# A change to a kernel

A Trainium2 kernel in Tile. Each change is traced through the code before it is run; then its result is given, and at the end why.

## The inputs

From the reference program:

~~~python
kernel_name = 'mk_adj_ffn_d2_adj_256_032f1b'
~~~

The reference program's inputs, by name, type and shape:

~~~text
x: float32 [128, 64, 256]
adj: int32 [128, 64, 64]
L0_gnn_W: float32 [256, 256]
L0_gnn_a: float32 [512, 1]
L0_ffn_router_w: float32 [8, 256]
L0_ffn_w1: float32 [8, 256, 256]
L0_ffn_b1: float32 [8, 256]
L0_ffn_w2: float32 [8, 256, 256]
L0_ffn_b2: float32 [8, 256]
L1_gnn_W: float32 [256, 256]
L1_gnn_a: float32 [512, 1]
L1_ffn_Wg: float32 [256, 8]
L1_ffn_bg: float32 [8]
L1_ffn_bias: float32 [8]
L1_ffn_W1: float32 [8, 256, 512]
L1_ffn_b1: float32 [8, 512]
L1_ffn_W2: float32 [8, 512, 256]
L1_ffn_b2: float32 [8, 256]
~~~

## The kernel

This version passes the check below.

~~~python
from contextlib import ExitStack
import concourse.bass as bass
import concourse.tile as tile
from concourse import mybir
from concourse.masks import make_identity, make_upper_triangular
from concourse._compat import with_exitstack
F32 = mybir.dt.float32
I32 = mybir.dt.int32
AF = mybir.ActivationFunctionType
ALU = mybir.AluOpType
AX = mybir.AxisListType
SP = mybir.EngineType.SP
ORDERED = {SP, mybir.EngineType.PE, mybir.EngineType.DVE, mybir.EngineType.Activation}
P = 128
NG = 64
D = 256
KD = D // P
E = 8
TT = 4
TB = TT * P
NEG_BIG = 9000000000000000.0
LN_EPS = 1e-5
ALPHA = 0.2
SL = 256
ST = SL // P
ROW = [D + 2, D + 4]
META = D
@with_exitstack
def adj_ffn_kernel(
    ctx: ExitStack,
    tc: tile.TileContext,
    x: bass.AP,
    adj: bass.AP,
    gnn_w: list,
    gnn_a: list,
    router: list,
    w1: list,
    b1: list,
    w2: list,
    b2: list,
    bg: bass.AP,
    gbias: bass.AP,
    out: bass.AP,
):
    nc = tc.nc
    N = x.shape[0]
    NT = N // P
    NB = N // TB
    CUT = NB // 2 + 1
    CAP = N + 2 * SL
    SB = 2 * TB // SL
    FIRST = 3
    LAG = 2
    SF = SB * LAG + E - 1
    KS = (2 * LAG + 2) * SB // 2
    HC = [w.shape[2] // P for w in w1]
    O2 = [KD * h * P for h in HC]
    OB2 = [o + h * D for o, h in zip(O2, HC)]
    OB1 = [o + D for o in OB2]
    WC = [o + h for o, h in zip(OB1, HC)]
    const = ctx.enter_context(tc.tile_pool(name="const", bufs=1))
    work = ctx.enter_context(tc.tile_pool(name="work", bufs=3))
    small = ctx.enter_context(tc.tile_pool(name="small", bufs=2))
    slot = ctx.enter_context(tc.tile_pool(name="slot", bufs=2))
    ps_c = ctx.enter_context(tc.tile_pool(name="ps_c", bufs=2, space=bass.MemoryType.PSUM))
    ps_s = ctx.enter_context(tc.tile_pool(name="ps_s", bufs=1, space=bass.MemoryType.PSUM))
    x_t = x.rearrange("(b t p) d -> b p t d", t=TT, p=P)
    adj_t = adj.rearrange("(b t p) j -> b p t j", t=TT, p=P)
    out_t = out.rearrange("(b t p) d -> b p t d", t=TT, p=P)
    def dram(name, shape):
        return nc.dram_tensor(name, shape, F32, kind="Internal").ap()
    lists = [dram(f"lists{l}", (E * CAP + E * SL, ROW[l])) for l in range(2)]
    bcat = [dram(f"bcat{l}", (E, P, D + HC[l])) for l in range(2)]
    mid = dram("mid", (N, D))
    res = [dram(f"res{i}", (2 * N, D)) for i in range(2)]
    mid_t = mid.rearrange("(b t p) d -> b p t d", t=TT, p=P)
    res_t = [r.rearrange("(b t p k) d -> b p t (k d)", t=TT, p=P, k=2) for r in res]
    sums_t = [mid_t, out_t]
    def part(b):
        return int(b >= CUT)
    ctx.enter_context(tc.manual_schedule(engines=ORDERED))
    ident = const.tile([P, P], F32, name="ident")
    make_identity(nc, ident)
    imod = const.tile([P, NG], F32, name="imod")
    nc.gpsimd.tensor_tensor(imod, ident[:, 0:NG], ident[:, NG : 2 * NG], ALU.add)
    same = const.tile([P, P], F32, name="same")
    nc.gpsimd.memset(same, 0.0)
    for g in range(2):
        r = slice(g * NG, (g + 1) * NG)
        nc.gpsimd.memset(same[r, r], 1.0)
    nhalf = const.tile([P, TT], F32, name="nhalf")
    nc.gpsimd.memset(nhalf, -0.5)
    before = const.tile([P, P], F32, name="before")
    make_upper_triangular(nc, before, 1.0, diag=False)
    ones = const.tile([P, P], F32, name="ones")
    nc.gpsimd.memset(ones, 1.0)
    order = const.tile([P, E], F32, name="order")
    eidx = const.tile([P, E + 1], F32, name="eidx")
    start = const.tile([P, E], F32, name="start")
    upto = const.tile([P, E, E], F32, name="upto")
    nc.gpsimd.memset(upto, 0.0)
    for e in range(E):
        nc.gpsimd.memset(order[:, e : e + 1], float(E - e))
        nc.gpsimd.memset(eidx[:, e : e + 1], float(e))
        nc.gpsimd.memset(start[:, e : e + 1], float(e * CAP))
        nc.gpsimd.memset(upto[:, e, 0 : e + 1], 1.0)
    nc.gpsimd.memset(eidx[:, E : E + 1], float(E))
    pad = const.tile([P, ST, ROW[1]], F32, name="pad")
    nc.gpsimd.memset(pad, 0.0)
    nc.gpsimd.memset(pad[:, :, META : META + 1], float(2 * N))
    nc.gpsimd.memset(pad[:, :, META + 1 : META + 2], -1.0)
    pT_bd = [const.tile([P, TT, P], F32, name=f"pT_bd{i}") for i in range(3)]
    for t in pT_bd:
        nc.gpsimd.memset(t, 0.0)
    gw, av = [], []
    def load_gw(l):
        gw.append(const.tile([P, KD, D + 2], F32, name=f"gw{l}"))
        av.append(const.tile([P, KD, 2], F32, name=f"av{l}"))
        nc.sync.dma_start(
            out=gw[l][:, :, 0:D], in_=gnn_w[l].rearrange("(k p) f -> p k f", p=P)
        )
        nc.sync.dma_start(out=av[l], in_=gnn_a[l])
    def make_gw(l):
        wt = work.tile([P, KD, D], F32, tag="xt", name=f"wt{l}", bufs=2)
        for o in range(KD):
            pt = ps_c.tile([P, D], F32, tag="a", name=f"pwt{l}_{o}")
            for k in range(KD):
                nc.tensor.transpose(
                    pt[:, k * P : (k + 1) * P], gw[l][:, k, o * P : (o + 1) * P], ident
                )
            nc.scalar.copy(wt[:, o, :], pt)
        for k in range(KD):
            pa = ps_c.tile([P, 2], F32, tag="a", name=f"pa{l}_{k}")
            for o in range(KD):
                nc.tensor.matmul(
                    pa,
                    lhsT=wt[:, o, k * P : (k + 1) * P],
                    rhs=av[l][:, o, :],
                    start=(o == 0),
                    stop=(o == KD - 1),
                )
            nc.scalar.copy(gw[l][:, k, D : D + 2], pa)
    rw = [const.tile([P, KD, E], F32, name=f"rw{l}") for l in range(2)]
    gb2 = const.tile([P, 2, E], F32, name="gb2")
    def load_router():
        for l in range(2):
            nc.sync.dma_start(out=rw[l], in_=router[l].rearrange("(k p) e -> p k e", p=P))
        nc.sync.dma_start(out=gb2[:, 0, :], in_=bg.partition_broadcast(P))
        nc.sync.dma_start(out=gb2[:, 1, :], in_=gbias.partition_broadcast(P))
    def counted(name, shape, pattern, base, mult):
        ti = work.tile(shape, I32, tag="ee", name=f"{name}_i")
        nc.gpsimd.iota(ti, pattern=pattern, base=base, channel_multiplier=mult)
        t = const.tile(shape, F32, name=name)
        nc.vector.tensor_copy(t, ti)
        return t
    def gather_biases(l):
        tb = work.tile([P, E, D + HC[l]], F32, tag="yb", name=f"tb{l}", bufs=2)
        nc.sync.dma_start(
            out=tb[:, :, 0:D],
            in_=b2[l].rearrange("e d -> (e d)").partition_broadcast(P).rearrange(
                "p (e d) -> p e d", e=E
            ),
        )
        nc.sync.dma_start(out=tb[:, :, D : D + HC[l]], in_=b1[l])
        if l == 0:
            nc.vector.tensor_scalar(tb[:, :, 0:D], tb[:, :, 0:D], -2.0, None, ALU.add)
        return tb
    def put_biases(l, tb):
        nc.sync.dma_start(out=bcat[l].rearrange("e p d -> p e d"), in_=tb)
    def ln_stats(xb, name):
        st = small.tile([P, TT, 6], F32, tag="st", name=f"st_{name}")
        mv = small.tile([P, TT, 2], F32, tag="mv", name=f"mv_{name}", bufs=4)
        for t in range(TT):
            nc.vector.bn_stats(st[:, t, :], xb[:, t, :])
            nc.vector.bn_aggr(mv[:, t, :], st[:, t, :])
        ve = small.tile([P, TT], F32, tag="ve", name=f"ve_{name}")
        nc.vector.tensor_scalar(ve, mv[:, :, 1], LN_EPS, None, ALU.add)
        rs = small.tile([P, TT], F32, tag="rs", name=f"rs_{name}", bufs=4)
        nc.gpsimd.tensor_tensor(rs, ve, nhalf, ALU.pow)
        return mv, rs
    def ln_apply(xb, stats, outs, name):
        mv, rs = stats
        nb = small.tile([P, TT], F32, tag="nb", name=f"nb_{name}", bufs=4)
        nc.vector.scalar_tensor_tensor(nb, mv[:, :, 0], -1.0, rs, ALU.mult, ALU.mult)
        for t in range(TT):
            nc.scalar.activation(
                outs(t), xb[:, t, :], AF.Identity, bias=nb[:, t : t + 1], scale=rs[:, t : t + 1]
            )
        return nb
    def transposed(src, tag, ptag, name, both):
        xt = work.tile([P, KD, TB], F32, tag=tag, name=f"xt_{name}", bufs=2)
        for k in range(KD):
            pt = ps_c.tile([P, TB], F32, tag=ptag, name=f"pt_{name}_{k}")
            for t in range(TT):
                nc.tensor.transpose(
                    pt[:, t * P : (t + 1) * P], src[:, t, k * P : (k + 1) * P], ident
                )
            if k % 2 == 0 and not both:
                nc.vector.tensor_copy(xt[:, k, :], pt)
            else:
                nc.scalar.copy(xt[:, k, :], pt)
        return xt
    def attend(l, b, blk):
        name = f"g{l}_{b}"
        xs, yb, ai = blk["in"]
        if l > 0:
            for t in range(TT):
                for k in range(2):
                    nc.vector.scalar_tensor_tensor(
                        xs[:, t, :],
                        yb[:, t, k * D : (k + 1) * D],
                        cs[:, b * TT + t, k : k + 1],
                        xs[:, t, :],
                        ALU.mult,
                        ALU.add,
                    )
        yield
        stats = ln_stats(xs, name)
        m = work.tile([P, TT, NG], F32, tag="cap", name=f"cap_{name}")
        nc.gpsimd.tensor_scalar(m, ai, 0.0, -NEG_BIG, ALU.is_le, ALU.mult)
        yield
        xn = work.tile([P, TT, D], F32, tag="xn", name=f"xn_{name}", bufs=2)
        ln_apply(xs, stats, lambda t: xn[:, t, :], name)
        yield
        xt = transposed(xn, "xt", "a", name, l == 0 and b < FIRST)
        yield
        wh = work.tile([P, TT, D + 2], F32, tag="wh", name=f"wh_{name}")
        for t in range(TT):
            pw = ps_c.tile([P, D + 2], F32, tag="a", name=f"pw_{name}_{t}")
            for k in range(KD):
                nc.tensor.matmul(
                    pw,
                    lhsT=xt[:, k, t * P : (t + 1) * P],
                    rhs=gw[l][:, k, :],
                    start=(k == 0),
                    stop=(k == KD - 1),
                )
            nc.scalar.copy(wh[:, t, :], pw)
        yield
        sm2 = work.tile([P, TT, NG], F32, tag="sm2", name=f"sm2_{name}")
        nc.vector.tensor_tensor(
            sm2,
            imod.unsqueeze(1).to_broadcast([P, TT, NG]),
            wh[:, :, D + 1 : D + 2].to_broadcast([P, TT, NG]),
            ALU.mult,
        )
        yield
        pe = ps_c.tile([P, TT, NG], F32, tag="a", name=f"pe_{name}")
        nc.tensor.matmul(pe, lhsT=same, rhs=sm2, start=True, stop=False)
        nc.tensor.matmul(
            pe,
            lhsT=ident,
            rhs=wh[:, :, D : D + 1].to_broadcast([P, TT, NG]),
            start=False,
            stop=True,
        )
        ee = work.tile([P, TT, NG], F32, tag="ee", name=f"ee_{name}")
        if l == 1:
            nc.scalar.copy(ee, pe)
            nc.vector.scalar_tensor_tensor(ee, ee, ALPHA, ee, ALU.mult, ALU.max)
            nc.vector.tensor_tensor(ee, ee, m, ALU.add)
        else:
            nc.vector.tensor_tensor(ee, pe, m, ALU.add)
        mx = small.tile([P, TT], F32, tag="emx", name=f"emx_{name}")
        nc.vector.tensor_reduce(mx, ee, AX.X, ALU.max, negate=True)
        sm = small.tile([P, TT], F32, tag="esm", name=f"esm_{name}")
        for t in range(TT):
            nc.scalar.activation(
                ee[:, t, :], ee[:, t, :], AF.Exp, bias=mx[:, t : t + 1],
                accum_out=sm[:, t : t + 1],
            )
        yield
        rc = small.tile([P, TT], F32, tag="erc", name=f"erc_{name}")
        nc.vector.reciprocal(rc, sm)
        nc.vector.tensor_tensor(ee, ee, rc.unsqueeze(2).to_broadcast([P, TT, NG]), ALU.mult)
        yield
        pp = ps_c.tile([NG, TT, P], F32, tag="a", name=f"pp_{name}")
        for t in range(TT):
            nc.tensor.transpose(pp[:, t, :], ee[:, t, :], ident)
        pT = pT_bd[(NB * l + b) % 3]
        nc.vector.tensor_copy(pT[0:NG, :, 0:NG], pp[:, :, 0:NG])
        nc.scalar.copy(pT[NG:P, :, NG:P], pp[:, :, NG:P])
        yield
        po, ex = [], []
        for h in range(TT // 2):
            po.append(ps_c.tile([P, 2, D], F32, tag="a", name=f"po_{name}_{h}"))
            for j in range(2):
                nc.tensor.matmul(
                    po[h][:, j, :],
                    lhsT=pT[:, 2 * h + j, :],
                    rhs=wh[:, 2 * h + j, 0:D],
                    start=True,
                    stop=True,
                )
            ex.append(work.tile([P, 2, D], F32, tag="ex", name=f"ex_{name}_{h}"))
            nc.scalar.activation(ex[h], po[h], AF.Exp)
        yield
        xb = work.tile([P, TT, D], F32, tag="xb", name=f"xb_{name}")
        blk["xb"] = xb
        rs = [slice(2 * h, 2 * h + 2) for h in range(TT // 2)]
        for h, r in enumerate(rs):
            nc.vector.scalar_tensor_tensor(xb[:, r, :], po[h], 0.0, xs[:, r, :], ALU.max, ALU.add)
        yield
        for h, r in enumerate(rs):
            nc.vector.scalar_tensor_tensor(
                xb[:, r, :], ex[h], 1.0, xb[:, r, :], ALU.min, ALU.add
            )
    def largest(lg, name):
        mx = small.tile([P, TT], F32, tag="mx", name=f"mx_{name}", bufs=4)
        nc.vector.tensor_reduce(mx, lg, AX.X, ALU.max)
        eq = small.tile([P, TT, E], F32, tag="eq", name=f"eq_{name}")
        nc.vector.tensor_tensor(
            eq, lg, mx.unsqueeze(2).to_broadcast([P, TT, E]), ALU.is_equal
        )
        nc.vector.tensor_tensor(
            eq, eq, order.unsqueeze(1).to_broadcast([P, TT, E]), ALU.mult
        )
        mo = small.tile([P, TT], F32, tag="mo", name=f"mo_{name}", bufs=4)
        nc.vector.tensor_reduce(mo, eq, AX.X, ALU.max)
        oh = small.tile([P, TT, E], F32, tag="oh", name=f"oh_{name}", bufs=4)
        nc.vector.tensor_tensor(
            oh, eq, mo.unsqueeze(2).to_broadcast([P, TT, E]), ALU.is_equal
        )
        return mx, mo, oh
    cs = const.tile([P, NT, 2], F32, name="cs")
    base = [start, start]
    done = [None, None]
    written = [[], []]
    filled = [[], []]
    summed = []
    def unordered(group, ins, keep=()):
        tc.declare_no_dep(
            ins.ins, group=group, keep=[i.ins for i in keep], reason="different rows"
        )
        tc.add_to_no_dep_group(group, ins.ins)
    def route(l, b, blk):
        name = f"r{l}_{b}"
        xb = blk["xb"]
        stats = ln_stats(xb, name)
        yield
        tn = work.tile([P, TT, ROW[1]], F32, tag="tn", name=f"tn_{name}")
        nb = ln_apply(xb, stats, lambda t: tn[:, t, 0:D], name)
        if l == 0:
            rs1 = small.tile([P, TT], F32, tag="rs1", name=f"rs1_{name}")
            nc.vector.tensor_scalar(rs1, stats[1], 1.0, None, ALU.add)
        yield
        tT = transposed(tn, "tT", "r", name, l == 0 and b < FIRST)
        yield
        pl = ps_c.tile([P, TT, E], F32, tag="r", name=f"pl_{name}")
        for t in range(TT):
            for k in range(KD):
                nc.tensor.matmul(
                    pl[:, t, :],
                    lhsT=tT[:, k, t * P : (t + 1) * P],
                    rhs=rw[l][:, k, :],
                    start=(k == 0),
                    stop=(k == KD - 1),
                )
        lg = small.tile([P, TT, E], F32, tag="lg", name=f"lg_{name}")
        if l == 0:
            nc.vector.tensor_copy(lg, pl)
        else:
            nc.vector.tensor_tensor(lg, pl, gb2[:, 0:1, :].to_broadcast([P, TT, E]), ALU.add)
            nc.vector.tensor_tensor(lg, lg, gb2[:, 1:2, :].to_broadcast([P, TT, E]), ALU.add)
        m1, o1, oh1 = largest(lg, f"{name}a")
        if l == 0:
            for t in range(TT):
                nc.scalar.activation(
                    xb[:, t, :], xb[:, t, :], AF.Identity, bias=nb[:, t : t + 1],
                    scale=rs1[:, t : t + 1],
                )
        ins = nc.gpsimd.dma_start(out=sums_t[l][b], in_=xb)
        if l == 1:
            unordered("sums", ins)
            summed.append(ins)
        yield
        l2 = small.tile([P, TT, E], F32, tag="l2", name=f"l2_{name}")
        nc.vector.scalar_tensor_tensor(l2, oh1, -1e30, lg, ALU.mult, ALU.add)
        m2, o2, oh2 = largest(l2, f"{name}b")
        mm = small.tile([P, TT, E], F32, tag="mm", name=f"mm_{name}")
        nc.vector.tensor_tensor(mm, oh1, oh2, ALU.add)
        q = small.tile([P, TT], F32, tag="q", name=f"q_{name}")
        nc.vector.tensor_tensor(q, m2, m1, ALU.subtract)
        yield
        nc.scalar.activation(q, q, AF.Exp)
        yield
        r = slice(b * TT, (b + 1) * TT)
        c1 = small.tile([P, TT], F32, tag="c1", name=f"c1_{name}")
        nc.vector.tensor_scalar(c1, q, 1.0, None, ALU.add)
        nc.vector.tensor_scalar(
            tn[:, :, META + 1 : META + 2], o1.unsqueeze(2), -1.0, float(E), ALU.mult, ALU.add
        )
        if l == 0:
            nc.vector.tensor_copy(tn[:, :, META : META + 1], token2[:, r].unsqueeze(2))
            w1st, w2nd, less = cs[:, r, 0:1], cs[:, r, 1:2], 0.0
        else:
            nc.vector.tensor_copy(tn[:, :, META : META + 1], token[:, r].unsqueeze(2))
            w1st, w2nd, less = tn[:, :, META + 2 : META + 3], tn[:, :, META + 3 : META + 4], 1.0
        nc.vector.reciprocal(w1st, c1.unsqueeze(2))
        nc.vector.scalar_tensor_tensor(
            w2nd, q.unsqueeze(2), less, w1st, ALU.subtract, ALU.mult
        )
        yield
        pn = ps_c.tile([P, 2, TT * E], F32, tag="r", name=f"pn_{name}")
        mf = mm.rearrange("p t e -> p (t e)")
        nc.tensor.matmul(pn[:, 0, :], lhsT=before, rhs=mf, start=True, stop=True)
        nc.tensor.matmul(pn[:, 1, :], lhsT=ones, rhs=mf, start=True, stop=True)
        at = small.tile([P, TT + 1, E], F32, tag="at", name=f"at_{name}", bufs=3)
        nc.vector.tensor_copy(at[:, 0, :], base[l])
        for t in range(TT):
            nc.vector.tensor_tensor(
                at[:, t + 1, :], at[:, t, :], pn[:, 1, t * E : (t + 1) * E], ALU.add
            )
        base[l] = at[:, TT, :]
        ps = small.tile([P, TT, E], F32, tag="ps", name=f"ps_{name}")
        nc.vector.tensor_tensor(
            ps, pn[:, 0, :].rearrange("p (t e) -> p t e", e=E), at[:, 0:TT, :], ALU.add
        )
        pos = small.tile([P, 2, TT], F32, tag="pos", name=f"pos_{name}")
        for k, oh in enumerate((oh1, oh2)):
            nc.vector.tensor_tensor(oh, oh, ps, ALU.mult)
            nc.vector.tensor_reduce(pos[:, k, :], oh, AX.X, ALU.add)
        ix = small.tile([P, 2, TT], I32, tag="ix", name=f"ix_{name}")
        nc.vector.tensor_copy(ix, pos)
        yield
        wr = []
        for t in range(TT):
            for k in range(2):
                ins = nc.gpsimd.indirect_dma_start(
                    out=lists[l],
                    out_offset=bass.IndirectOffsetOnAxis(ap=ix[:, k, t : t + 1], axis=0),
                    in_=tn[:, t, 0 : ROW[l]],
                    in_offset=None,
                )
                unordered(f"lists{l}", ins, keep=filled[l])
                wr.append(ins)
        written[l].append(wr)
        yield
        if b - (CUT if b >= CUT and l == 0 else 0) >= LAG:
            slots.take(l, b, SB, plan(l, f"p{l}_{b}", SB, False))
        if b == NB - 1 or (l == 0 and b == CUT - 1):
            fill_up(l, b)
            slots.take(l, b, SF, plan(l, f"p{l}_{b}r", SF, True), True)
    def fill_up(l, b):
        bi = small.tile([P, E], I32, tag="bi", name=f"bi{l}_{b}")
        nc.vector.tensor_copy(bi, base[l])
        wr = []
        for e in range(E):
            r = nc.values_load(
                bi[0:1, e : e + 1], engines=[SP], min_val=0, max_val=E * CAP - SL,
                skip_runtime_bounds_check_because="a list ends within its room",
            )
            ins = nc.sync.dma_start(
                out=lists[l][bass.ds(r, SL), :].rearrange("(t p) d -> p t d", p=P),
                in_=pad[:, :, 0 : ROW[l]],
            )
            unordered(f"lists{l}", ins)
            wr.append(ins)
        written[l].append(wr)
        filled[l].extend(wr)
    def plan(l, name, n, last):
        if done[l] is None:
            du = small.tile([P, E + 1], F32, tag="du", name=f"du_{name}", bufs=3)
            nc.vector.tensor_scalar(du, eidx, float(CAP // SL), None, ALU.mult)
            done[l] = du
        lf = small.tile([P, E], F32, tag="lf", name=f"lf_{name}")
        nc.vector.scalar_tensor_tensor(lf, done[l][:, 0:E], -float(SL), base[l], ALU.mult, ALU.add)
        gt = small.tile([P, E, KS], F32, tag="gt", name=f"gt_{name}")
        if not last:
            nc.vector.tensor_scalar(lf, lf, float(SL - 1), None, ALU.subtract)
        nc.vector.tensor_tensor(
            gt,
            lf.unsqueeze(2).to_broadcast([P, E, KS]),
            steps.unsqueeze(1).to_broadcast([P, E, KS]),
            ALU.is_gt,
        )
        ns = small.tile([P, E], F32, tag="ns", name=f"ns_{name}")
        nc.vector.tensor_reduce(ns, gt, AX.X, ALU.add)
        cu = small.tile([P, E, E], F32, tag="cu", name=f"cu_{name}")
        nc.vector.tensor_tensor(cu, upto, ns.unsqueeze(1).to_broadcast([P, E, E]), ALU.mult)
        cum = small.tile([P, E], F32, tag="cum", name=f"cum_{name}")
        nc.vector.tensor_reduce(cum, cu, AX.X, ALU.add)
        ge = small.tile([P, SF, E + 1], F32, tag="ge", name=f"ge_{name}")
        nc.vector.tensor_tensor(
            ge[:, 0:n, 0:E],
            cum.unsqueeze(1).to_broadcast([P, n, E]),
            snum[:, 0:n].unsqueeze(2).to_broadcast([P, n, E]),
            ALU.is_le,
        )
        es = small.tile([P, SF], F32, tag="es", name=f"es_{name}", bufs=5)
        nc.vector.tensor_reduce(es[:, 0:n], ge[:, 0:n, 0:E], AX.X, ALU.add)
        pv = small.tile([P, E + 1], F32, tag="pv", name=f"pv_{name}")
        nc.vector.tensor_tensor(pv[:, 0:E], cum, ns, ALU.subtract)
        nc.vector.tensor_scalar(pv[:, E : E + 1], eidx[:, 0:1], float(SB * LAG), None, ALU.add)
        w = small.tile([P, E + 1], F32, tag="w", name=f"w_{name}")
        nc.vector.tensor_tensor(w, done[l], pv, ALU.subtract)
        nc.vector.tensor_tensor(
            ge[:, 0:n, :],
            eidx.unsqueeze(1).to_broadcast([P, n, E + 1]),
            es[:, 0:n].unsqueeze(2).to_broadcast([P, n, E + 1]),
            ALU.is_equal,
        )
        nc.vector.tensor_tensor(
            ge[:, 0:n, :], ge[:, 0:n, :], w.unsqueeze(1).to_broadcast([P, n, E + 1]), ALU.mult
        )
        us = small.tile([P, SF], F32, tag="us", name=f"us_{name}")
        nc.vector.tensor_reduce(us[:, 0:n], ge[:, 0:n, :], AX.X, ALU.add)
        tab = small.tile([P, 2, SF], I32, tag="tab", name=f"tab_{name}", bufs=5)
        nc.vector.tensor_tensor(tab[:, 0, 0:n], us[:, 0:n], snum[:, 0:n], ALU.add)
        nc.vector.tensor_scalar(tab[:, 1, 0:n], es[:, 0:n], float(E - 1), None, ALU.min)
        if last:
            tk = ns
        else:
            tk = small.tile([P, E], F32, tag="tk", name=f"tk_{name}")
            nc.vector.tensor_scalar(tk, pv[:, 0:E], -1.0, float(n), ALU.mult, ALU.add)
            nc.vector.scalar_tensor_tensor(tk, tk, 0.0, ns, ALU.max, ALU.min)
        du = small.tile([P, E + 1], F32, tag="du", name=f"du2_{name}", bufs=3)
        nc.vector.tensor_copy(du[:, E : E + 1], done[l][:, E : E + 1])
        nc.vector.tensor_tensor(du[:, 0:E], done[l][:, 0:E], tk, ALU.add)
        done[l] = du
        if last:
            at = small.tile([P, E], F32, tag="bu", name=f"bu_{name}")
            nc.vector.tensor_scalar(at, du[:, 0:E], float(SL), None, ALU.mult)
            base[l] = at
        return es, tab, sum(written[l], [])
    def fetch(l, name, s, tab, filled):
        u = nc.values_load(
            tab[0:1, 0, s : s + 1], engines=[SP], min_val=0, max_val=(E * CAP + E * SL) // SL - 1,
            skip_runtime_bounds_check_because="the plan's units are within the lists",
        )
        xg = slot.tile([P, ST, ROW[1]], F32, tag="xg", name=f"xg_{name}", bufs=8)
        ins = nc.sync.dma_start(
            out=xg[:, :, 0 : ROW[l]],
            in_=lists[l][bass.ds(u * SL, SL), :].rearrange("(t p) d -> p t d", p=P),
        )
        unordered(f"lists{l}", ins, keep=filled)
        return xg
    class Slots:
        def __init__(self):
            self.all = []
            self.nf = self.nw = self.nx = self.nh = self.ny = 0
            self.limit = 0
            self.ready = None
            self.last = []
        def take(self, l, b, n, plan, rest=False):
            es, tab, ins = plan
            for s in range(n):
                self.all.append(
                    {"l": l, "s": s, "es": es, "tab": tab, "filled": ins,
                     "part": part(b), "sums": list(summed), "rest": rest}
                )
        def fetch(self):
            self.limit = self.nf
            while self.nf < min(len(self.all), self.ny + 8):
                sl = self.all[self.nf]
                sl["xg"] = fetch(sl["l"], f"s{self.nf}", sl["s"], sl["tab"], sl["filled"])
                self.nf += 1
        def weights(self):
            k = self.nw
            self.nw += 1
            sl = self.all[k]
            l = sl["l"]
            e = nc.values_load(
                sl["tab"][0:1, 1, sl["s"] : sl["s"] + 1], engines=[SP], min_val=0, max_val=E - 1,
                skip_runtime_bounds_check_because="the plan's experts are below E",
            )
            wc = slot.tile([P, WC[l]], F32, tag="wc", name=f"wc_s{k}", bufs=4)
            nc.sync.dma_start(
                out=wc[:, 0 : O2[l]].rearrange("p (k f) -> p k f", k=KD),
                in_=w1[l][bass.ds(e, 1), :, :].rearrange("o (k p) f -> p (o k) f", p=P),
            )
            nc.sync.dma_start(
                out=wc[:, O2[l] : OB2[l]].rearrange("p (k f) -> p k f", k=HC[l]),
                in_=w2[l][bass.ds(e, 1), :, :].rearrange("o (k p) f -> p (o k) f", p=P),
            )
            nc.sync.dma_start(
                out=wc[:, OB2[l] : WC[l]],
                in_=bcat[l][bass.ds(e, 1), :, :].rearrange("o p f -> (o p) f"),
            )
            sl["wc"] = wc
        def ahead(self):
            while self.nw < min(self.ny + 4, len(self.all)):
                self.weights()
        def x(self):
            k = self.nx
            if k == min(self.limit, self.nf) or k > self.nh:
                return
            self.nx += 1
            sl = self.all[k]
            self.ahead()
            xg = sl["xg"]
            px = ps_s.tile([P, KD, SL], F32, tag="px", name=f"px_s{k}")
            for c in range(KD):
                for t in range(ST):
                    nc.tensor.transpose(
                        px[:, c, t * P : (t + 1) * P], xg[:, t, c * P : (c + 1) * P], ident
                    )
            xT = slot.tile([P, KD, SL], F32, tag="xT", name=f"xT_s{k}")
            nc.vector.tensor_copy(xT, px)
            to = slot.tile([P, ST], I32, tag="to", name=f"to_s{k}", bufs=8)
            other = xg[:, :, META + 1], sl["es"][:, sl["s"] : sl["s"] + 1]
            if sl["l"] == 0:
                nc.vector.scalar_tensor_tensor(
                    to, *other, xg[:, :, META], ALU.not_equal, ALU.add
                )
            else:
                if sl["rest"]:
                    free = slot.tile([P, ST], F32, tag="free", name=f"free_s{k}")
                    nc.vector.tensor_tensor(free, xg[:, :, META], place, ALU.subtract)
                    le = slot.tile([P, ST, SL], F32, tag="le", name=f"le_s{k}", bufs=1)
                    for t in range(ST):
                        nc.vector.tensor_scalar(
                            le[:, t, :], places, free[:, t : t + 1], None, ALU.is_ge
                        )
                    sl["le"] = le
                else:
                    nc.vector.tensor_copy(to, xg[:, :, META])
                cf = slot.tile([P, ST], F32, tag="cf", name=f"cf_s{k}", bufs=6)
                nc.vector.scalar_tensor_tensor(
                    cf, *other, xg[:, :, META + 3], ALU.not_equal, ALU.mult
                )
                nc.vector.tensor_tensor(cf, cf, xg[:, :, META + 2], ALU.add)
                sl["cf"] = cf
            sl["xT"], sl["to"] = xT, to
        def spare(self, k):
            sl = self.all[k]
            at = sl["xg"][:, :, META]
            le = sl["le"]
            pu = ps_c.tile([P, ST], F32, tag="r", name=f"pu_s{k}")
            for u in range(ST):
                for t in range(ST):
                    nc.tensor.matmul(
                        pu[:, u : u + 1],
                        lhsT=le[:, t, u * P : (u + 1) * P],
                        rhs=ones[:, 0:1],
                        start=(t == 0),
                        stop=(t == ST - 1),
                    )
            ix = slot.tile([P, ST], F32, tag="ix", name=f"ix_s{k}")
            nc.vector.scalar_tensor_tensor(ix, place, -2.0 * N, pu, ALU.add, ALU.add)
            nc.vector.scalar_tensor_tensor(ix, at, 2.0 * N, ix, ALU.is_equal, ALU.mult)
            nc.vector.tensor_tensor(sl["to"], ix, at, ALU.add)
        def h(self):
            k = self.nh
            self.weighted()
            if k == self.nx or k == self.ny + 2:
                return
            self.nh += 1
            sl = self.all[k]
            l = sl["l"]
            wc, xT = sl["wc"], sl["xT"]
            hT = slot.tile([P, HC[l], SL], F32, tag="hT", name=f"hT_s{k}")
            for f in range(0, HC[l], 2):
                ph = ps_s.tile([P, 2, SL], F32, tag="ph", name=f"ph_s{k}_{f}", bufs=2)
                for j in range(2):
                    for c in range(KD):
                        o = c * HC[l] * P + (f + j) * P
                        nc.tensor.matmul(
                            ph[:, j, :],
                            lhsT=wc[:, o : o + P],
                            rhs=xT[:, c, :],
                            start=(c == 0),
                            stop=(c == KD - 1),
                        )
                for j in range(2):
                    nc.scalar.activation(
                        hT[:, f + j, :], ph[:, j, :], AF.Gelu if l == 0 else AF.Relu,
                        bias=wc[:, OB1[l] + f + j : OB1[l] + f + j + 1],
                    )
            sl["hT"] = hT
            if l == 1 and sl["rest"]:
                self.spare(k)
        def y(self):
            k = self.ny
            self.weighted()
            if k == self.nh:
                return
            self.ny += 1
            sl = self.all[k]
            l = sl["l"]
            wc, hT = sl["wc"], sl["hT"]
            py = ps_s.tile([P, ST, D], F32, tag="py", name=f"py_s{k}")
            for t in range(ST):
                for f in range(HC[l]):
                    nc.tensor.matmul(
                        py[:, t, :],
                        lhsT=hT[:, f, t * P : (t + 1) * P],
                        rhs=wc[:, O2[l] + f * D : O2[l] + (f + 1) * D],
                        start=(f == 0),
                        stop=(f == HC[l] - 1),
                    )
            ys = slot.tile([P, ST, D], F32, tag="ys", name=f"ys_s{k}", bufs=4)
            nc.vector.tensor_tensor(
                ys, py, wc[:, OB2[l] : OB1[l]].unsqueeze(1).to_broadcast([P, ST, D]), ALU.add
            )
            sl["ys"] = ys
            for t in range(ST):
                if l == 0:
                    ins = nc.gpsimd.indirect_dma_start(
                        out=res[sl["part"]],
                        out_offset=self.row(sl, t),
                        in_=ys[:, t, :],
                        in_offset=None,
                        bounds_check=2 * N - 1,
                        oob_is_err=False,
                    )
                    unordered(f"res{sl['part']}", ins)
            if l == 1:
                self.ready = k
            self.ahead()
        def row(self, sl, t):
            return bass.IndirectOffsetOnAxis(ap=sl["to"][:, t : t + 1], axis=0)
        def weighted(self):
            k = self.ready
            if k is None:
                return
            self.ready = None
            sl = self.all[k]
            ys, cf = sl["ys"], sl["cf"]
            now = []
            for t in range(ST):
                nc.scalar.activation(
                    ys[:, t, :], ys[:, t, :], AF.Identity, scale=cf[:, t : t + 1]
                )
                ins = nc.gpsimd.indirect_dma_start(
                    out=out,
                    out_offset=self.row(sl, t),
                    in_=ys[:, t, :],
                    in_offset=None,
                    compute_op=ALU.add,
                )
                unordered("sums", ins, keep=self.last + sl["sums"])
                now.append(ins)
            self.last = now
    def load_block(l, b, first=None):
        tag, bufs = ("yb", 2) if l == 0 and b == FIRST else ("xs", 3)
        xs = work.tile([P, TT, D], F32, tag=tag, name=f"xs{l}_{b}", bufs=bufs)
        yb = None
        nc.sync.dma_start(out=xs, in_=(mid_t if l else x_t)[b])
        if first:
            first()
        if l:
            yb = work.tile([P, TT, 2 * D], F32, tag="yb", name=f"yb{l}_{b}", bufs=2)
            nc.sync.dma_start(out=yb, in_=res_t[part(b)][b])
        ai = work.tile([P, TT, NG], I32, tag="adj", name=f"adj{l}_{b}")
        nc.sync.dma_start(out=ai, in_=adj_t[b])
        return xs, yb, ai
    def rest_of_lists(l):
        for e in range(E):
            r = E * CAP + e * SL
            nc.sync.dma_start(
                out=lists[l][r : r + SL, :].rearrange("(t p) d -> p t d", p=P),
                in_=pad[:, :, 0 : ROW[l]],
            )
    slots = Slots()
    blks = [{"l": l, "b": b} for l in range(2) for b in range(NB)]
    def there(i):
        return 0 <= i < len(blks) and blks[i]
    def load(i, first=None):
        if there(i):
            k = blks[i]
            if k["l"]:
                assert all(s["l"] or s["part"] != part(k["b"]) for s in slots.all[slots.ny :])
            k["in"] = load_block(k["l"], k["b"], first)
            k["a"] = attend(k["l"], k["b"], k)
    def a(i, n=1):
        if there(i):
            for _ in range(n):
                next(blks[i]["a"], None)
    def r(i, n=1):
        if there(i):
            k = blks[i]
            if "r" not in k:
                k["r"] = route(k["l"], k["b"], k)
            for _ in range(n):
                next(k["r"], None)
    h, y, x = slots.h, slots.y, slots.x
    load(0, lambda: load_gw(0))
    load(1)
    load(2)
    load_router()
    load(FIRST)
    a(0, 2)
    make_gw(0)
    a(0)
    a(1, 2)
    token2 = counted("token2", [P, NT], [[2 * P, NT]], 0, 2)
    token = counted("token", [P, NT], [[P, NT]], 0, 1)
    place = counted("place", [P, ST], [[P, ST]], 0, 1)
    att = lambda b: [(a, b)] * 9 + [(a, b, 2), (a, b)]
    chains = [
        (0, att(0)[3:] + [(r, 0)] * 10),
        (1, att(1)[2:] + [(r, 1)] * 10),
        (2, att(2) + [(r, 2)] * 9),
        (8, att(3) + [(r, 3)] * 2),
        (12, [(a, 4)] * 3),
    ]
    turn = 0
    while any(c for _, c in chains):
        for first, chain in chains:
            if turn >= first and chain:
                stage, *what = chain.pop(0)
                stage(*what)
        if turn == 2:
            places = counted("places", [P, SL], [[1, SL]], 0, 0)
            steps = counted("steps", [P, KS], [[SL, KS]], 0, 0)
            snum = counted("snum", [P, SF], [[1, SF]], 0, 0)
            tb = gather_biases(0)
        if turn == 5:
            put_biases(0, tb)
            load_gw(1)
            tb = gather_biases(1)
            put_biases(1, tb)
        if turn in (6, 8):
            load(4 + (turn - 6) // 2)
        if turn == 11:
            make_gw(1)
            for l in range(2):
                rest_of_lists(l)
        turn += 1
    r(2)
    slots.fetch()
    slots.ahead()
    for t in range(FIRST, len(blks)):
        n = t + 1
        more = slots.nf - slots.ny > SB or len(slots.all) - slots.ny > SB
        if t + 3 != NB:
            load(t + 3)
        a(n)
        h()
        x()
        a(n)
        r(t - 1)
        a(n)
        h()
        r(t)
        slots.fetch()
        if more:
            x()
        a(n)
        r(t)
        if t + 2 != NB:
            a(t + 2)
        y()
        a(n)
        (h if more else x)()
        r(t)
        a(n)
        y()
        a(t + 2, 1 + (t + 2 == NB))
        if more:
            x()
        a(n)
        r(t)
        h()
        a(n)
        if more:
            y()
        x()
        a(n)
        h()
        r(n)
        y()
        a(t + 2)
        r(t)
        r(t)
        y()
        slots.fetch()
        x()
        r(n)
        r(t)
        if t + 3 == NB:
            load(t + 3)
    r(len(blks) - 1)
    slots.fetch()
    h()
    x()
    while slots.ny < len(slots.all):
        h()
        x()
        y()
        slots.fetch()
    slots.weighted()
def kernel(**inputs):
    import numpy as _np
    import concourse.bacc as _bacc
    from concourse.bass_utils import run_bass_kernel_spmd as _run
    a = {n: _np.ascontiguousarray(v) for n, v in inputs.items()}
    def laid(v):
        return _np.ascontiguousarray(v)
    def scores(v):
        return laid(v.reshape(2, KD, P).transpose(2, 1, 0))
    def hidden(v):
        return laid(v.reshape(E, -1, P).transpose(2, 0, 1))
    nc = _bacc.Bacc("TRN2", target_bir_lowering=False, num_devices=1)
    arrays = {}
    def given(name, v):
        arrays[f"in_{name}_dram"] = v
        return nc.dram_tensor(
            f"in_{name}_dram", v.shape, mybir.dt.from_np(v.dtype), kind="ExternalInput"
        ).ap()
    n, g, d = a["x"].shape
    args = [
        given("x", a["x"].reshape(n * g, d)),
        given("adj", a["adj"].reshape(n * g, g)),
        [given(f"gnn_w{l}", a[f"L{l}_gnn_W"]) for l in range(2)],
        [given(f"gnn_a{l}", scores(a[f"L{l}_gnn_a"])) for l in range(2)],
        [given("router0", laid(a["L0_ffn_router_w"].T)), given("router1", a["L1_ffn_Wg"])],
        [given("w1_0", a["L0_ffn_w1"]), given("w1_1", a["L1_ffn_W1"])],
        [given("b1_0", hidden(a["L0_ffn_b1"])), given("b1_1", hidden(a["L1_ffn_b1"]))],
        [given("w2_0", a["L0_ffn_w2"]), given("w2_1", a["L1_ffn_W2"])],
        [given("b2_0", a["L0_ffn_b2"]), given("b2_1", a["L1_ffn_b2"])],
        given("bg", a["L1_ffn_bg"]),
        given("bias", a["L1_ffn_bias"]),
    ]
    out = nc.dram_tensor("out_dram", (n * g, d), F32, kind="ExternalOutput").ap()
    with tile.TileContext(nc) as tc:
        adj_ffn_kernel(tc, *args, out)
    r = _run(nc, [arrays], core_ids=[0])
    return r.results[0]["out_dram"].reshape(n, g, d)
~~~

## The check

Each version is built for the chip and then run in the instruction-level simulator with its race detector on. The run must end, and the outputs must be finite and agree with the reference within bounds. A version can fail by a data race, a semaphore race, a deadlock, NaN or inf, wrong values, a read of memory that it has not written, or a refusal by the build. The simulator fills memory that was never written with NaN and refuses most reads of bytes that still belong to an earlier tile. Tile gives a tile its slot at its first write; tiles of one tag take their slots in the order in which the code first writes them, while other ready work may be reordered; a deadlock over slots is found when the kernel is built.

## Change 1, to the kernel above

~~~diff
--- before.py
+++ after.py
@@ -75,7 +75,6 @@
     res = [dram(f"res{i}", (2 * N, D)) for i in range(2)]
     mid_t = mid.rearrange("(b t p) d -> b p t d", t=TT, p=P)
     res_t = [r.rearrange("(b t p k) d -> b p t (k d)", t=TT, p=P, k=2) for r in res]
-    sums_t = [mid_t, out_t]
     def part(b):
         return int(b >= CUT)
     ctx.enter_context(tc.manual_schedule(engines=ORDERED))
@@ -88,6 +87,8 @@
     for g in range(2):
         r = slice(g * NG, (g + 1) * NG)
         nc.gpsimd.memset(same[r, r], 1.0)
+    mean = const.tile([P, P], F32, name="mean")
+    nc.gpsimd.memset(mean, 1.0 / D)
     nhalf = const.tile([P, TT], F32, name="nhalf")
     nc.gpsimd.memset(nhalf, -0.5)
     before = const.tile([P, P], F32, name="before")
@@ -120,6 +121,12 @@
             out=gw[l][:, :, 0:D], in_=gnn_w[l].rearrange("(k p) f -> p k f", p=P)
         )
         nc.sync.dma_start(out=av[l], in_=gnn_a[l])
+    def centred(w, n, name):
+        pm = ps_c.tile([P, n], F32, tag="a", name=f"pm_{name}")
+        for k in range(KD):
+            nc.tensor.matmul(pm, lhsT=mean, rhs=w[:, k, :], start=(k == 0), stop=(k == KD - 1))
+        for k in range(KD):
+            nc.vector.tensor_tensor(w[:, k, :], w[:, k, :], pm, ALU.subtract)
     def make_gw(l):
         wt = work.tile([P, KD, D], F32, tag="xt", name=f"wt{l}", bufs=2)
         for o in range(KD):
@@ -140,6 +147,7 @@
                     stop=(o == KD - 1),
                 )
             nc.scalar.copy(gw[l][:, k, D : D + 2], pa)
+        centred(gw[l], D + 2, f"gw{l}")
     rw = [const.tile([P, KD, E], F32, name=f"rw{l}") for l in range(2)]
     gb2 = const.tile([P, 2, E], F32, name="gb2")
     def load_router():
@@ -219,10 +227,7 @@
         m = work.tile([P, TT, NG], F32, tag="cap", name=f"cap_{name}")
         nc.gpsimd.tensor_scalar(m, ai, 0.0, -NEG_BIG, ALU.is_le, ALU.mult)
         yield
-        xn = work.tile([P, TT, D], F32, tag="xn", name=f"xn_{name}", bufs=2)
-        ln_apply(xs, stats, lambda t: xn[:, t, :], name)
-        yield
-        xt = transposed(xn, "xt", "a", name, l == 0 and b < FIRST)
+        xt = transposed(xs, "xt", "a", name, l == 0 and b < FIRST)
         yield
         wh = work.tile([P, TT, D + 2], F32, tag="wh", name=f"wh_{name}")
         for t in range(TT):
@@ -235,7 +240,7 @@
                     start=(k == 0),
                     stop=(k == KD - 1),
                 )
-            nc.scalar.copy(wh[:, t, :], pw)
+            nc.scalar.activation(wh[:, t, :], pw, AF.Identity, scale=stats[1][:, t : t + 1])
         yield
         sm2 = work.tile([P, TT, NG], F32, tag="sm2", name=f"sm2_{name}")
         nc.vector.tensor_tensor(
@@ -338,13 +343,7 @@
         xb = blk["xb"]
         stats = ln_stats(xb, name)
         yield
-        tn = work.tile([P, TT, ROW[1]], F32, tag="tn", name=f"tn_{name}")
-        nb = ln_apply(xb, stats, lambda t: tn[:, t, 0:D], name)
-        if l == 0:
-            rs1 = small.tile([P, TT], F32, tag="rs1", name=f"rs1_{name}")
-            nc.vector.tensor_scalar(rs1, stats[1], 1.0, None, ALU.add)
-        yield
-        tT = transposed(tn, "tT", "r", name, l == 0 and b < FIRST)
+        tT = transposed(xb, "tT", "r", name, l == 0 and b < FIRST)
         yield
         pl = ps_c.tile([P, TT, E], F32, tag="r", name=f"pl_{name}")
         for t in range(TT):
@@ -357,20 +356,19 @@
                     stop=(k == KD - 1),
                 )
         lg = small.tile([P, TT, E], F32, tag="lg", name=f"lg_{name}")
-        if l == 0:
-            nc.vector.tensor_copy(lg, pl)
-        else:
-            nc.vector.tensor_tensor(lg, pl, gb2[:, 0:1, :].to_broadcast([P, TT, E]), ALU.add)
-            nc.vector.tensor_tensor(lg, lg, gb2[:, 1:2, :].to_broadcast([P, TT, E]), ALU.add)
+        nc.vector.tensor_tensor(
+            lg, pl, stats[1].unsqueeze(2).to_broadcast([P, TT, E]), ALU.mult
+        )
+        for i in range(2 * l):
+            nc.vector.tensor_tensor(
+                lg, lg, gb2[:, i : i + 1, :].to_broadcast([P, TT, E]), ALU.add
+            )
         m1, o1, oh1 = largest(lg, f"{name}a")
-        if l == 0:
-            for t in range(TT):
-                nc.scalar.activation(
-                    xb[:, t, :], xb[:, t, :], AF.Identity, bias=nb[:, t : t + 1],
-                    scale=rs1[:, t : t + 1],
-                )
-        ins = nc.gpsimd.dma_start(out=sums_t[l][b], in_=xb)
+        yield
+        tn = work.tile([P, TT, ROW[1]], F32, tag="tn", name=f"tn_{name}")
+        nb = ln_apply(xb, stats, lambda t: tn[:, t, 0:D], name)
         if l == 1:
+            ins = nc.gpsimd.dma_start(out=out_t[b], in_=xb)
             unordered("sums", ins)
             summed.append(ins)
         yield
@@ -383,6 +381,16 @@
         nc.vector.tensor_tensor(q, m2, m1, ALU.subtract)
         yield
         nc.scalar.activation(q, q, AF.Exp)
+        yield
+        if l == 0:
+            rs1 = small.tile([P, TT], F32, tag="rs1", name=f"rs1_{name}")
+            nc.vector.tensor_scalar(rs1, stats[1], 1.0, None, ALU.add)
+            for t in range(TT):
+                nc.scalar.activation(
+                    xb[:, t, :], xb[:, t, :], AF.Identity, bias=nb[:, t : t + 1],
+                    scale=rs1[:, t : t + 1],
+                )
+            nc.gpsimd.dma_start(out=mid_t[b], in_=xb)
         yield
         r = slice(b * TT, (b + 1) * TT)
         c1 = small.tile([P, TT], F32, tag="c1", name=f"c1_{name}")
@@ -780,20 +788,21 @@
     load(2)
     load_router()
     load(FIRST)
-    a(0, 2)
+    a(0, 3)
     make_gw(0)
-    a(0)
-    a(1, 2)
+    centred(rw[0], E, "rw0")
+    a(1, 3)
     token2 = counted("token2", [P, NT], [[2 * P, NT]], 0, 2)
     token = counted("token", [P, NT], [[P, NT]], 0, 1)
     place = counted("place", [P, ST], [[P, ST]], 0, 1)
-    att = lambda b: [(a, b)] * 9 + [(a, b, 2), (a, b)]
+    att = lambda b: [(a, b, 2)] + [(a, b)] * 6 + [(a, b, 2), (a, b)]
+    rou = lambda b: [(r, b, 2), (r, b, 2)] + [(r, b)] * 6
     chains = [
-        (0, att(0)[3:] + [(r, 0)] * 10),
-        (1, att(1)[2:] + [(r, 1)] * 10),
-        (2, att(2) + [(r, 2)] * 9),
-        (8, att(3) + [(r, 3)] * 2),
-        (12, [(a, 4)] * 3),
+        (0, att(0)[2:] + rou(0)),
+        (2, att(1)[2:] + rou(1)),
+        (2, att(2) + rou(2)),
+        (8, att(3) + [(r, 3)]),
+        (12, [(a, 4, 2)]),
     ]
     turn = 0
     while any(c for _, c in chains):
@@ -815,6 +824,7 @@
             load(4 + (turn - 6) // 2)
         if turn == 11:
             make_gw(1)
+            centred(rw[1], E, "rw1")
             for l in range(2):
                 rest_of_lists(l)
         turn += 1
@@ -839,6 +849,7 @@
             x()
         a(n)
         r(t)
+        r(t)
         if t + 2 != NB:
             a(t + 2)
         y()
@@ -860,14 +871,13 @@
         a(n)
         h()
         r(n)
+        r(t)
         y()
-        a(t + 2)
         r(t)
         r(t)
         y()
         slots.fetch()
         x()
-        r(n)
         r(t)
         if t + 3 == NB:
             load(t + 3)
~~~

### Trace

1. Hunks in order.
 - `sums_t` goes; the writes now name `mid_t[b]` and `out_t[b]`.
 - New const `mean` [128,128], 512 B per partition, memset by Pool to 1/256.
 - New `centred`: PSUM tag "a" tile `pm`, KD=2 matmuls, then a DVE subtract in place on `w`.
 - `make_gw` ends with `centred(gw[l], D + 2, ...)`.
 - `attend`: `xn` (tag "xn", 2 bufs) and one yield go; the transpose takes `xs`; `wh` is scaled by `stats[1]`.
 - `route`: the transpose takes `xb`; `lg` is `pl` times rs; `tn`/`ln_apply` come after the logits; `rs1` and the mid DMA come after the Exp.
 - Prologue: `a(0, 3)`, `a(1, 3)`, `centred(rw[0])`, new `att`, `rou` and chain starts; `centred(rw[1])` at turn 11.
 - Steady loop: two `r(t)` added, one `a(t + 2)` and one `r(n)` removed.

2. Algebra. rs·(x−mu)·W equals rs·x·(W − column mean of W). `lhsT=mean` summed over k=0,1 puts the column mean on all 128 partitions. The two score columns D, D+1 are linear in W, so centring them is also right. In layer 1 the `gb2` biases come after the multiplication by rs, as they should. The +1 left in layer 0's `xb` vanishes under centred weights. Values hold.

3. Operands. `pm` is at most 258 fp32, within one 2 KiB bank. The DVE subtract has one PSUM input and one SBUF input, inside the Trainium skill's limit of one PSUM tensor input per VectorE instruction. `lg` likewise has only `pl` in PSUM. The `wh` activation takes a [P,1] SBUF scale. Space: 512 B added, 2·4·256·4 = 8192 B removed.

4. Stage counts. `attend` now has 11 pieces: s1 add, s2 stats, s3 xt, s4 wh, s5 sm2, s6 pe, s7 rc, s8 pp, s9 po, s10 xb, s11 last. `att` gives 2+6+2+1 = 11. The steady loop gives nine `a(n)` after two `a(t + 2)`: 11. `route` has 11: r1 stats, r2 tT, r3 logits with `oh1`, r4 tn, r5 l2 with `oh2`, r6 Exp, r7 rs1 and mid, r8 c1, r9 pn/pos, r10 scatter, r11 take. The steady loop gives one `r(n)`, nine `r(t)`, one `r(t - 1)`: 11. `rou` gives 10; r11 does nothing for blocks 0 and 1 (b < LAG), and `r(2)` after the loop supplies block 2's. The counts agree.

5. Does `a(1, 3)` deadlock on tag "xt" (2 bufs)? First writes are now xt of A0, `wt0`, xt of A1. A0's xt is read only at s4 in turn 0, later in program order. `wt0` is finished inside `make_gw(0)`, so its slot is free. Slots must come from whichever is free: the passing code writes `tb1` at turn 5 while `xs0_3` still holds the older "yb" slot, and a fixed rotation there would hold up SP's `load(4)`, which A4's stats need before A3 finishes. A1's xt takes the slot of `wt0`.

6. Prologue turns. Chain 0: `att(0)[2:]` has 7 entries, turns 0–6; `rou(0)`: turn 7 r1,r2; turn 8 r3,r4; then r5 t9, r6 t10, r7 t11, r8 t12, r9 t13, r10 t14. Chain 1 starts at 2: 7 entries, turns 2–8; r1,r2 t9; r3,r4 t10; r5 t11; r9 t15. Chain 2 starts at 2: 9 entries, turns 2–10; r1,r2 t11; r3,r4 t12; r5 t13; r9 t17.

7. Tags "rs" and "mv" (4 bufs): stats are taken as A0, A1, A2 (t2), R0 t7, A3 t8, R1 t9, R2 t11, A4 t12, R3 t17. R0's rs ends at t11, ahead of R2's in that turn; A3's ends at t10. At most three or four are live. "xb" (3): A0 t5–t11, A1 t7–t13, A2 t9–t15, A3 at t15; enough. "tn" (3): t8–t14, t10–t16, t12–t18; enough. "mm" (2): R2 writes at t13 after chain 0's r9 in the same turn; enough.

8. Tag "oh" has `bufs=4`, and each route takes two. Their last access is r9: `nc.vector.tensor_tensor(oh, oh, ps, ALU.mult)` followed by the reduce. First writes: R0 `oh1` t8, R0 `oh2` t9, R1 `oh1` t10, R1 `oh2` t11, R2 `oh1` t12. At t12 R0 and R1 still hold all four, since R0's r9 comes at t13 and R1's at t15. The fifth first write needs R0's slot.

9. Can R0's r9 go ahead of it? Both are DVE instructions, and `tc.manual_schedule(engines=ORDERED)` lists `mybir.EngineType.DVE`. In code order R2's `nc.vector.tensor_tensor(oh, eq, ...)` stands before R0's r9 multiplication. DVE waits for a slot that only a later DVE instruction releases: a cycle. In the old schedule R0 took `oh1` at t11 and finished r8 (its pn stage) at t15, while R2's `oh1` came at t16, so four were enough.

10. Rest. Steady state: `oh` of block t lives from the second to the eighth `r(t)` of one iteration, so two are live. `po` fills both "a" slots between s9 and s10; only an r6 and `h` come between, neither using "a". `mid` is written at r7, long before the layer 1 loads.

11. The algebra, operands and stage counts hold. The certain fault is the fifth `oh` tile in turn 12 of the prologue, independent of data and met while slots are assigned. The forecast is a deadlock found at the build; the remaining doubt is whether the manual order lets DVE reorder.

Verdict before the run: it deadlocks (chance of passing: 10 in 100).

### Result

The version deadlocked.

~~~text
DeadlockException: Deadlock detected!
Tile oh_r0_2a_789 (needed by I-790, InstTensorTensor from kernel.py::326) is waiting for a slot of tag 'oh' of pool 'small' (bufs=4); all of that tag's slots are held by oh_r0_0a_517, oh_r0_0b_564, oh_r0_1a_642, oh_r0_1b_686.
If the tiles on a line above must be live at the same time, raise bufs= for their tag or give some of them another tag.
  line 927, in kernel: with tile.TileContext(nc) as tc:
~~~

## Trying a fix

Step 8 already found this. Waiting tile `oh_r0_2a_789` (I-790) is its fifth first write, R2's `oh1` in turn 12; the four named holders are its R0 and R1 pairs, filling `bufs=4`. Three routes overlap, so tag 'oh' needs room for at least five tiles.

~~~diff
--- before.py
+++ after.py
@@ -323,5 +323,5 @@
         mo = small.tile([P, TT], F32, tag="mo", name=f"mo_{name}", bufs=4)
         nc.vector.tensor_reduce(mo, eq, AX.X, ALU.max)
-        oh = small.tile([P, TT, E], F32, tag="oh", name=f"oh_{name}", bufs=4)
+        oh = small.tile([P, TT, E], F32, tag="oh", name=f"oh_{name}", bufs=6)
         nc.vector.tensor_tensor(
             oh, eq, mo.unsqueeze(2).to_broadcast([P, TT, E]), ALU.is_equal
~~~

Six slots hold both `oh` tiles of R0, R1 and R2, so turn 12 waits on no later DVE instruction. Two more slots of 128 B per partition fit in the 8192 B that "xn" gave up. The recounted "mo", "mx", "mm", "q", "nb", "tn", "xb", "rs" and "mv" lifetimes stay within their buffers. What remains is a fault hidden behind the build error, in the new order or in rounding that flips a routing choice. Chance of passing: 85 in 100.

The patched version passed the check.

The run passed, which confirms that `bufs=6` on tag 'oh' cures the fault for the check and that no second fault hid behind it; the patched version was not run on a chip. No order is added and nothing of the change is given up except 256 B per partition. By the count of turns five slots would do, though no run tested five. Starting chain 2 a turn later was another place to mend by the same count; no run tested it.

## Why change 1 failed

The rule that decides the case is that a slot passes to a new tile only after the last access of the old one, and under `tc.manual_schedule` with DVE in `ORDERED` that access cannot be moved ahead of the DVE instruction that waits for the slot. It comes from the message and the code. Before the change, route 0 reached pn/pos four turns after its first `oh` (turns 11 and 15), and route 2 took its first `oh` five turns after route 0's, in turn 16, so four slots were enough. The change turns these into five turns and four (pn/pos in turn 13, route 2's first `oh` in turn 12): a route holds its `oh` tiles a turn longer, and route 2 follows route 0 a turn closer.

On a chip. The build stops while the instructions are being ordered, so no program exists and nothing reaches a chip.

The trace in hindsight. The forecast was right, and steps 8 and 9 decided it. Recounted, the turns of step 6, the stage counts of step 4, the lifetimes of step 7 and the old turns 11, 15 and 16 in step 9 agree with the code. The doubt whether the manual order lets DVE reorder is settled: it did not rescue this order. Step 5's free-slot choice is an inference; it fits the failing result, where route 1 already holds `oh` tiles and so A1's `xt` had been given a slot, and the patched version, which passes, fits it too. The trace named no second fault, and the run of the patched version showed none.

To carry over. When a change shifts stages between interleaved chains under a manual engine order, recount for every tag the turns of first write and last access against `bufs`, including tags whose own lines are unchanged.
